# Deeper software pipeline for the output tail of the graph-attention kernel: later normalise, ELU, x-load and store stages, with three peeled rounds

A Trainium2 kernel in raw Bass, reviewed for correctness before it was run.

## The reference

~~~python
import numpy as np
import jax
import jax.numpy as jnp
def _softmax(x, axis=-1):
    return jax.nn.softmax(x, axis=axis)
def _gelu(x):
    return jax.nn.gelu(x, approximate=True)
def _silu(x):
    return jax.nn.silu(x)
def _sigmoid(x):
    return jax.nn.sigmoid(x)
def _layernorm(x, axis=-1, eps=1e-5):
    m = jnp.mean(x, axis=axis, keepdims=True)
    v = jnp.var(x, axis=axis, keepdims=True)
    return (x - m) / jnp.sqrt(v + eps)
def _scatter_add(tgt, idx, src, axis=0):
    return tgt.at[idx].add(src)
def _segment_sum(src, seg, n):
    return jax.ops.segment_sum(src, seg, n)
kernel_name = 'mk_adj_preln_d1_adj_64_7ad53e'
def setup_inputs(seed: int = 0):
    np.random.seed(seed)
    _w = jnp.asarray
    def _rec_inputs():
        import jax
        import jax.numpy as jnp
        _gk = jax.random.key(seed)
        x = -9.806e-05 + 1 * jax.random.normal(jax.random.fold_in(_gk, 1), (8192, 64), jnp.float32)
        _a = jax.random.bernoulli(jax.random.fold_in(_gk, 2), 0.000488281, (8192, 8192))
        _a = jnp.logical_or(_a, jnp.swapaxes(_a, -1, -2))
        _a = jnp.logical_or(_a, jnp.eye(8192, dtype=bool))
        adj = _a.astype(jnp.int32)
        return x, adj
    x, adj = _rec_inputs()
    def _L0_gnn_setup():
        import jax, jax.numpy as jnp
        import numpy as np
        ALPHA = 0.2
        NEG_BIG = -9000000000000000.0
        key = jax.random.key(seed)
        k1, k2, k3, k4, k5 = jax.random.split(key, 5)
        N, M, F_in, F_out = (8192, 8192, 64, 64)
        item_embs = jax.random.normal(k1, (N, F_in), dtype=jnp.float32)
        entity_embs = jax.random.normal(k2, (M, F_in), dtype=jnp.float32)
        adj = jax.random.randint(k3, (N, M), 0, 2, dtype=jnp.int32)
        W = jax.random.normal(k4, (F_in, F_out), dtype=jnp.float32)
        a = jax.random.normal(k5, (2 * F_out, 1), dtype=jnp.float32)
        return {'item_embs': item_embs, 'entity_embs': entity_embs, 'adj': adj, 'W': W, 'a': a}
    _L0_gnn_all = _L0_gnn_setup()
    _L0_gnn_in = {k: v for k, v in _L0_gnn_all.items() if k in ('entity_embs', 'W', 'a', )}
    del _L0_gnn_all
    return {
        "x": x,
        "adj": adj,
        "L0_gnn_entity_embs": _L0_gnn_in["entity_embs"],
        "L0_gnn_W": _L0_gnn_in["W"],
        "L0_gnn_a": _L0_gnn_in["a"],
    }
def reference(x, adj, L0_gnn_entity_embs, L0_gnn_W, L0_gnn_a):
    import jax
    import jax.numpy as jnp
    def _L0_gnn_ref(item_embs, entity_embs, adj, W, a):
        import jax, jax.numpy as jnp
        import numpy as np
        ALPHA = 0.2
        NEG_BIG = -9000000000000000.0
        F_out = W.shape[1]
        Wh = item_embs @ W
        We = entity_embs @ W
        a1 = a[:F_out, 0]
        a2 = a[F_out:, 0]
        scores = (Wh @ a1)[:, None] + (We @ a2)[None, :]
        e = jnp.where(scores > 0, scores, ALPHA * scores)
        e = jnp.where(adj > 0, e, NEG_BIG)
        attention = jax.nn.softmax(e, axis=1)
        entity_emb_weighted = attention @ entity_embs
        h_prime = entity_emb_weighted + item_embs
        return jax.nn.elu(h_prime)
    h = jnp.maximum(_layernorm(x, axis=-1), 0.0)
    x = x + _L0_gnn_ref(h, L0_gnn_entity_embs, adj, L0_gnn_W, L0_gnn_a)
    return x
_drawn_inputs = setup_inputs
def setup_inputs(seed=0):
    import zlib
    import numpy as np
    out = dict(_drawn_inputs(seed))
    spreads = {}
    factors = {}
    for name, (base, spread) in spreads.items():
        noise = np.random.default_rng([zlib.crc32(name.encode()), seed]).standard_normal(out[name].shape)
        drawn = base * np.exp(spread * noise) if base else spread * noise
        out[name] = jnp.asarray(drawn.astype(out[name].dtype))
    for name, factor in factors.items():
        out[name] = (out[name] * factor).astype(out[name].dtype)
    return out
~~~

## The kernel before

This version passed the check below.

~~~python
import concourse.bass as bass
from concourse import mybir
from contextlib import ExitStack
def graph_attention_kernel(nc, x, adj, entity, W, a, out):
    F32, BF16, I32 = mybir.dt.float32, mybir.dt.bfloat16, mybir.dt.int32
    ALU = mybir.AluOpType
    ACT = mybir.ActivationFunctionType
    AX = mybir.AxisListType
    P = nc.NUM_PARTITIONS
    N, F = x.shape
    M = entity.shape[0]
    NT = N // P
    NJ = M // P
    CH = 2048
    NC = M // CH
    BLK = 1024
    NB = M // BLK
    JB = BLK // P
    BPC = CH // BLK
    FA = F + 1
    BANK = 512
    SLOPE = 0.2
    UNIT = 2.0 ** -60
    EPS = 1e-5
    LOWEST = -3.0e38
    HUGE = 2.0 ** 40
    RING = 3
    ROUNDS = NT // RING
    PEELED = 2
    with ExitStack() as es:
        def sb(name, shape, dt=F32):
            return es.enter_context(nc.sbuf_tensor(name, shape, dt))
        def ps(name, shape):
            return es.enter_context(nc.psum_tensor(name, shape, F32))
        def sem(name):
            return es.enter_context(nc.semaphore(name))
        logits = sb("logits", [P, RING, M])
        adj_buf = sb("adj_buf", [P, 2, CH], I32)
        mask_buf = sb("mask_buf", [P, 2, CH], BF16)
        relu_buf = sb("relu_buf", [P, 2, CH])
        s2_rows = sb("s2_rows", [P, M])
        ent = sb("ent", [P, NJ, FA])
        weights = sb("weights", [P, 2, JB, P])
        ident = sb("ident", [P, P])
        w_sb = sb("w_sb", [F, F])
        wT_sb = sb("wT_sb", [F, F])
        a_sb = sb("a_sb", [F, 2])
        a_wide = sb("a_wide", [F, 2, P])
        u2_wide = sb("u2_wide", [F, P])
        u1_rows = sb("u1_rows", [P, 1, F])
        mean = sb("mean", [P, NT])
        var = sb("var", [P, NT])
        stats = sb("stats", [P, NT, 3])
        row = sb("row", [P, RING, 3])
        chunk_max = sb("chunk_max", [P, RING, NC])
        row_max = sb("row_max", [P, RING])
        row_lin = sb("row_lin", [P, RING])
        row_w = sb("row_w", [P, RING])
        row_bare = sb("row_bare", [P, RING])
        sumsT_sb = sb("sumsT_sb", [FA, P])
        inv_den = sb("inv_den", [P, 1])
        full_sums = sb("full_sums", [P, FA])
        ent_sum = sb("ent_sum", [P, FA])
        ones = sb("ones", [P, P])
        x_tile = sb("x_tile", [P, RING, F])
        h_tile = sb("h_tile", [P, RING, F])
        y_tile = sb("y_tile", [P, RING, F])
        neg_tile = sb("neg_tile", [P, RING, F])
        exp_tile = sb("exp_tile", [P, RING, F])
        out_tile = sb("out_tile", [P, RING, F])
        turned = ps("turned", [P, 2, JB, P])
        sumsT = ps("sumsT", [P, RING, BANK])
        sums = ps("sums", [P, BANK])
        x_all = logits[:, 2, 0:NT * F].rearrange("p (t f) -> p t f", f=F)
        tmp_all = logits[:, 2, NT * F:2 * NT * F].rearrange("p (t f) -> p t f", f=F)
        entT = logits[0:F, 1, :]
        s1x08, rstd, shift = stats[:, :, 0], stats[:, :, 1], stats[:, :, 2]
        wT_ps, u2_ps, u1_ps = sums[0:F, 0:F], sums[0:F, P:2 * P], sums[:, 2 * P:2 * P + F]
        ent_sum_ps = sums[:, 3 * P:3 * P + FA]
        params_here, ent_here, x_all_here = sem("params_here"), sem("ent_here"), sem("x_all_here")
        adj_here = [sem("adj_here0"), sem("adj_here1")]
        x_here = [sem(f"x_here{k}") for k in range(RING)]
        stored = [sem(f"stored{k}") for k in range(RING)]
        ident_step, ones_ready = sem("ident_step"), sem("ones_ready")
        wT_turned, wT_copied, wide_ready = sem("wT_turned"), sem("wT_copied"), sem("wide_ready")
        u_done, u_copied = sem("u_done"), sem("u_copied")
        entT_turned, entT_copied = sem("entT_turned"), sem("entT_copied")
        s2_done, s2_copied = sem("s2_done"), sem("s2_copied")
        ln_step, std_ready = sem("ln_step"), sem("std_ready")
        mask_ready = [sem("mask_ready0"), sem("mask_ready1")]
        z_ready, relu_ready = sem("z_ready"), sem("relu_ready")
        row_step, shifted = sem("row_step"), sem("shifted")
        block_turned, weights_ready = sem("block_turned"), sem("weights_ready")
        block_summed, sumsT_copied = sem("block_summed"), sem("sumsT_copied")
        sums_turned, y_step = sem("sums_turned"), sem("y_step")
        ent_summed, ent_sum_copied = sem("ent_summed"), sem("ent_sum_copied")
        h_ready, y_ready, neg_ready = sem("h_ready"), sem("y_ready"), sem("neg_ready")
        exp_ready, out_step = sem("exp_ready"), sem("out_step")
        block = es.enter_context(nc.Block())
        LN_STEPS = 11
        NS = M // BANK
        ROW_STEPS = 5
        OUT_STEPS = 4
        Y_STEPS = 2
        def periods(engine, body, last):
            for t in range(PEELED * RING):
                body(t, t % RING, t // RING)
            with engine.Fori(PEELED, ROUNDS, 1) as r:
                for k in range(RING):
                    body(r * RING + k, k, r)
            for t in range(ROUNDS * RING, last):
                body(t, t % RING, t // RING)
        def known_below(t, bound):
            return isinstance(t, int) and t < bound
        def in_range(t):
            return not isinstance(t, int) or 0 <= t < NT
        @block.sync
        def _(sp):
            sp.dma_start(w_sb[:, :], W[:, :]).then_inc(params_here, 16)
            for k in range(2):
                sp.dma_start(a_sb[:, k:k + 1], a[k * F:(k + 1) * F, :]).then_inc(params_here, 16)
            sp.dma_start(ent[:, :, 0:F], entity.rearrange("(c p) f -> p c f", p=P)).then_inc(ent_here, 16)
            sp.dma_start(x_all, x.rearrange("(t p) f -> p t f", p=P)).then_inc(x_all_here, 16)
            def load_tile(t, slot, r):
                for c in range(NC):
                    q = NC // 2 * t + c // 2
                    if not known_below(t, 1) or c >= 2:
                        sp.wait_ge(mask_ready[c % 2], q)
                    sp.dma_start(adj_buf[:, c % 2, :],
                                 adj[bass.ds(t * P, P), c * CH:(c + 1) * CH]).then_inc(adj_here[c % 2], 16)
            periods(sp, load_tile, NT)
        @block.gpsimd
        def _(pool):
            pool.memset(ent[:, :, F:FA], 1.0).then_inc(ones_ready, 1)
            pool.memset(ident[:, :], 0.0).then_inc(ident_step, 1)
            pool.wait_ge(ident_step, 1)
            pool.affine_select(out=ident[:, :], in_=ident[:, :], compare_op=ALU.not_equal, fill=1.0,
                               base=0, pattern=[[-1, P]], channel_multiplier=1).then_inc(ident_step, 1)
            pool.memset(ones[:, :], 1.0).then_inc(ones_ready, 1)
            pool.wait_ge(ones_ready, 2)
            def finish(t, slot, r):
                if not known_below(t, RING):
                    pool.wait_ge(stored[slot], 16 * r)
                pool.wait_ge(neg_ready, t + 1)
                pool.tensor_tensor(out_tile[:, slot, :], y_tile[:, slot, :], neg_tile[:, slot, :],
                                   ALU.add).then_inc(out_step, 1)
                pool.wait_ge(exp_ready, t + 1)
                pool.tensor_tensor(exp_tile[:, slot, :], exp_tile[:, slot, :], ones[:, 0:F],
                                   ALU.subtract).then_inc(out_step, 1)
                pool.wait_ge(out_step, OUT_STEPS * t + 2)
                pool.tensor_tensor(out_tile[:, slot, :], out_tile[:, slot, :], exp_tile[:, slot, :],
                                   ALU.add).then_inc(out_step, 1)
                pool.wait_ge(out_step, OUT_STEPS * t + 3)
                pool.tensor_tensor(out_tile[:, slot, :], out_tile[:, slot, :], x_tile[:, slot, :],
                                   ALU.add).then_inc(out_step, 1)
            periods(pool, finish, NT)
        @block.scalar
        def _(act):
            for q in range(NS):
                act.wait_ge(entT_turned, q + 1)
                nc.scalar.activation(entT[:, q * BANK:(q + 1) * BANK],
                                     turned[0:F, q % 2, 0:BANK // P, :], ACT.Copy).then_inc(entT_copied, 1)
            act.wait_ge(ent_summed, 1)
            nc.scalar.activation(ent_sum[:, :], ent_sum_ps, ACT.Copy).then_inc(ent_sum_copied, 1)
            act.wait_ge(ln_step, 6)
            nc.scalar.activation(rstd, var[:, :], ACT.Sqrt).then_inc(std_ready, 1)
            def make_relu(t, slot, c):
                n = NC * t + c
                act.wait_ge(z_ready, n + 1)
                if not known_below(t, 1) or c >= 2:
                    act.wait_ge(shifted, n - 1)
                act.wait_ge(row_step, ROW_STEPS * t + 1)
                nc.scalar.activation(relu_buf[:, c % 2, :], logits[:, slot, c * CH:(c + 1) * CH], ACT.Relu,
                                     bias=row[:, slot, 0:1], scale=4.0).then_inc(relu_ready, 1)
            def make_mask(t, c):
                q = NC // 2 * t + c // 2
                act.wait_ge(adj_here[c % 2], 16 * (q + 1))
                if not known_below(t, 1) or c >= 2:
                    act.wait_ge(z_ready, NC * t + c - 1)
                nc.scalar.activation(mask_buf[:, c % 2, :], adj_buf[:, c % 2, :], ACT.Relu, bias=1.0,
                                     scale=-1.0).then_inc(mask_ready[c % 2], 1)
            def make_weights(t, c):
                for b in range(c * BPC, (c + 1) * BPC):
                    act.wait_ge(block_turned, NB * t + b + 1)
                    if not known_below(t, 1) or b >= 2:
                        act.wait_ge(block_summed, NB * t + b - 1)
                    nc.scalar.activation(weights[:, b % 2, :, :], turned[:, b % 2, :, :],
                                         ACT.Exp).then_inc(weights_ready, 1)
            def make_h(t, slot, r):
                act.wait_ge(x_here[slot], 16 * (r + 1))
                if not known_below(t, RING):
                    act.wait_ge(y_ready, t - RING + 1)
                act.wait_ge(row_step, ROW_STEPS * t + 1)
                nc.scalar.activation(h_tile[:, slot, :], x_tile[:, slot, :], ACT.Relu,
                                     bias=row[:, slot, 2:3], scale=row[:, slot, 1:2]).then_inc(h_ready, 1)
            def make_neg(t, slot):
                act.wait_ge(y_ready, t + 1)
                if not known_below(t, RING):
                    act.wait_ge(out_step, OUT_STEPS * (t - RING + 1))
                nc.scalar.activation(neg_tile[:, slot, :], y_tile[:, slot, :], ACT.Relu,
                                     scale=-1.0).then_inc(neg_ready, 1)
            def make_exp(t, slot):
                act.wait_ge(neg_ready, t + 1)
                nc.scalar.activation(exp_tile[:, slot, :], neg_tile[:, slot, :], ACT.Exp,
                                     scale=-1.0).then_inc(exp_ready, 1)
            def load_x(t, slot):
                if not known_below(t, RING):
                    act.wait_ge(out_step, OUT_STEPS * (t - RING + 1))
                act.dma_start(x_tile[:, slot, :], x[bass.ds(t * P, P), :]).then_inc(x_here[slot], 16)
            def store_out(t, slot):
                act.wait_ge(out_step, OUT_STEPS * (t + 1))
                act.dma_start(out[bass.ds(t * P, P), :], out_tile[:, slot, :]).then_inc(stored[slot], 16)
            def period(t, slot, r):
                before = (slot - 1) % RING
                for c in range(NC):
                    if in_range(t - 1):
                        make_relu(t - 1, before, c)
                    if c == 0 and in_range(t - 4):
                        store_out(t - 4, before)
                    if c == 1 and in_range(t):
                        make_mask(t, 3)
                    if c == 3 and in_range(t + 1):
                        make_mask(t + 1, 1)
                    if c == 0 and in_range(t - 2):
                        make_weights(t - 2, NC - 1)
                    if c > 0 and in_range(t - 1):
                        make_weights(t - 1, c - 1)
                    if c == 1 and in_range(t - 3):
                        make_neg(t - 3, slot)
                    if c == 2 and in_range(t - 3):
                        make_exp(t - 3, slot)
                    if c == 2 and in_range(t - 1):
                        make_h(t - 1, before, r if slot else r - 1)
                    if c == 3 and in_range(t):
                        load_x(t, slot)
            make_mask(0, 1)
            periods(act, period, NT + 4)
            for slot in range(RING):
                act.wait_ge(stored[slot], 16 * len(range(slot, NT, RING)))
        @block.vector
        def _(dve):
            dve.wait_ge(params_here, 48)
            for k in range(2):
                dve.tensor_copy(a_wide[:, k, :], a_sb[:, k:k + 1].to_broadcast([F, P])).then_inc(wide_ready, 1)
            dve.wait_ge(wT_turned, 1)
            dve.tensor_copy(wT_sb[:, :], wT_ps).then_inc(wT_copied, 1)
            dve.wait_ge(u_done, 2)
            dve.tensor_copy(u2_wide[:, :], u2_ps).then_inc(u_copied, 1)
            dve.tensor_copy(u1_rows[:, 0, :], u1_ps).then_inc(u_copied, 1)
            def wide(col):
                return col.rearrange("p (t o) -> p t o", o=1).to_broadcast([P, NT, F])
            dve.wait_ge(x_all_here, 16)
            dve.tensor_reduce(mean[:, :], x_all, AX.X, ALU.add).then_inc(ln_step, 1)
            dve.wait_ge(ln_step, 1)
            dve.tensor_scalar(mean[:, :], mean[:, :], 1.0 / F, None, ALU.mult).then_inc(ln_step, 1)
            dve.wait_ge(ln_step, 2)
            dve.tensor_tensor(x_all, x_all, wide(mean[:, :]), ALU.subtract).then_inc(ln_step, 1)
            dve.wait_ge(ln_step, 3)
            dve.tensor_tensor(tmp_all, x_all, x_all, ALU.mult).then_inc(ln_step, 1)
            dve.wait_ge(ln_step, 4)
            dve.tensor_reduce(var[:, :], tmp_all, AX.X, ALU.add).then_inc(ln_step, 1)
            dve.wait_ge(ln_step, 5)
            dve.tensor_scalar(var[:, :], var[:, :], 1.0 / F, EPS, ALU.mult, ALU.add).then_inc(ln_step, 1)
            for q in range(NS):
                dve.wait_ge(s2_done, q + 1)
                dve.tensor_scalar(s2_rows[:, q * BANK:(q + 1) * BANK], sumsT[:, q % RING, :], UNIT, None,
                                  ALU.mult).then_inc(s2_copied, 1)
            dve.wait_ge(std_ready, 1)
            dve.reciprocal(rstd, rstd).then_inc(ln_step, 1)
            dve.wait_ge(ln_step, 7)
            dve.scalar_tensor_tensor(out=shift, in0=mean[:, :], scalar=-1.0, in1=rstd,
                                     op0=ALU.mult, op1=ALU.mult)
            dve.tensor_tensor(tmp_all, x_all, wide(rstd), ALU.mult).then_inc(ln_step, 1)
            dve.wait_ge(ln_step, 8)
            dve.wait_ge(u_copied, 2)
            dve.scalar_tensor_tensor(out=tmp_all, in0=tmp_all, scalar=0.0,
                                     in1=u1_rows[:, :, :].to_broadcast([P, NT, F]),
                                     op0=ALU.max, op1=ALU.mult).then_inc(ln_step, 1)
            dve.wait_ge(ln_step, 9)
            dve.tensor_reduce(s1x08, tmp_all, AX.X, ALU.add).then_inc(ln_step, 1)
            dve.wait_ge(ln_step, 10)
            dve.tensor_scalar(s1x08, s1x08, 1.0 - SLOPE, None, ALU.mult).then_inc(ln_step, 1)
            dve.wait_ge(ln_step, 11)
            def make_mask(t, c):
                q = NC // 2 * t + c // 2
                dve.wait_ge(adj_here[c % 2], 16 * (q + 1))
                if not known_below(t, 1) or c >= 2:
                    dve.wait_ge(z_ready, NC * t + c - 1)
                dve.tensor_scalar(mask_buf[:, c % 2, :], adj_buf[:, c % 2, :], 0.0, None,
                                  ALU.is_le).then_inc(mask_ready[c % 2], 1)
            def await_z(t, c):
                dve.wait_ge(mask_ready[c % 2], NC // 2 * t + c // 2 + 1)
                if not known_below(t, RING):
                    dve.wait_ge(block_turned, NB * (t - RING) + BPC * (c + 1))
            def make_z(t, slot, c):
                cols = slice(c * CH, (c + 1) * CH)
                dve.tensor_tensor_reduce(out=logits[:, slot, cols], in0=s2_rows[:, cols],
                                         in1=mask_buf[:, c % 2, :], scale=SLOPE / UNIT, scalar=LOWEST,
                                         op0=ALU.subtract, op1=ALU.max,
                                         accum_out=chunk_max[:, slot, c:c + 1]).then_inc(z_ready, 1)
            def row_a(t, slot):
                if not known_below(t, RING):
                    dve.wait_ge(h_ready, t - RING + 1)
                dve.tensor_copy(row[:, slot, :], stats[:, bass.ds(t, 1), :].squeeze(1)).then_inc(row_step, 1)
                dve.wait_ge(z_ready, NC * (t + 1))
                dve.tensor_reduce(row_max[:, slot:slot + 1], chunk_max[:, slot, :], AX.X,
                                  ALU.max).then_inc(row_step, 1)
            def row_b(t, slot):
                dve.wait_ge(row_step, ROW_STEPS * t + 2)
                dve.tensor_scalar(row_lin[:, slot:slot + 1], row_max[:, slot:slot + 1], 4.0,
                                  row[:, slot, 0:1], ALU.mult, ALU.add).then_inc(row_step, 1)
                dve.tensor_scalar(row_bare[:, slot:slot + 1], row_max[:, slot:slot + 1], -0.5 * SLOPE / UNIT,
                                  HUGE, ALU.is_le, ALU.mult).then_inc(row_step, 1)
            def row_c(t, slot):
                dve.wait_ge(row_step, ROW_STEPS * t + 4)
                dve.scalar_tensor_tensor(out=row_w[:, slot:slot + 1], in0=row_lin[:, slot:slot + 1], scalar=0.0,
                                         in1=row_max[:, slot:slot + 1], op0=ALU.max,
                                         op1=ALU.add).then_inc(row_step, 1)
            def shift_logits(t, slot, c):
                dve.wait_ge(row_step, ROW_STEPS * (t + 1))
                dve.wait_ge(relu_ready, NC * t + c + 1)
                cols = slice(c * CH, (c + 1) * CH)
                dve.scalar_tensor_tensor(out=logits[:, slot, cols], in0=logits[:, slot, cols],
                                         scalar=row_w[:, slot:slot + 1], in1=relu_buf[:, c % 2, :],
                                         op0=ALU.subtract, op1=ALU.add).then_inc(shifted, 1)
            def copy_sums(t, slot):
                dve.wait_ge(block_summed, NB * (t + 1))
                if not known_below(t, 1):
                    dve.wait_ge(sums_turned, t)
                dve.tensor_copy(sumsT_sb[:, :], sumsT[0:FA, slot, 0:P]).then_inc(sumsT_copied, 1)
            def y_a(t, slot):
                dve.wait_ge(sums_turned, t + 1)
                dve.scalar_tensor_tensor(out=full_sums[:, :], in0=ent_sum[:, :], scalar=row_bare[:, slot:slot + 1],
                                         in1=sums[:, 0:FA], op0=ALU.mult, op1=ALU.add).then_inc(y_step, 1)
            def y_b(t):
                dve.wait_ge(y_step, Y_STEPS * t + 1)
                dve.reciprocal(inv_den[:, :], full_sums[:, F:FA]).then_inc(y_step, 1)
            def y_c(t, slot):
                dve.wait_ge(y_step, Y_STEPS * t + 2)
                dve.wait_ge(h_ready, t + 1)
                if not known_below(t, RING):
                    dve.wait_ge(out_step, OUT_STEPS * (t - RING + 1))
                dve.scalar_tensor_tensor(out=y_tile[:, slot, :], in0=full_sums[:, 0:F], scalar=inv_den[:, :],
                                         in1=h_tile[:, slot, :], op0=ALU.mult, op1=ALU.add).then_inc(y_ready, 1)
            def period(t, slot, r):
                before, older = (slot - 1) % RING, (slot - 2) % RING
                for c in range(NC):
                    if in_range(t):
                        if c == 3 and in_range(t + 1):
                            make_mask(t + 1, 0)
                        make_z(t, slot, c)
                    if c == 0 and in_range(t - 1):
                        row_b(t - 1, before)
                    if c == 0 and in_range(t):
                        make_mask(t, 2)
                    if c == 0 and in_range(t - 1):
                        row_c(t - 1, before)
                    if c == 1 and in_range(t - 2):
                        copy_sums(t - 2, older)
                    if c == 3 and in_range(t - 2):
                        y_b(t - 2)
                    if c < NC - 1 and in_range(t):
                        await_z(t, c + 1)
                    if c == NC - 1 and in_range(t + 1):
                        await_z(t + 1, 0)
                    if in_range(t - 1):
                        shift_logits(t - 1, before, c)
                    if c == 2 and in_range(t - 2):
                        y_a(t - 2, older)
                    if c == 3 and in_range(t - 2):
                        y_c(t - 2, older)
                if in_range(t):
                    row_a(t, slot)
            make_mask(0, 0)
            await_z(0, 0)
            dve.wait_ge(ent_sum_copied, 1)
            periods(dve, period, NT + 2)
        @block.tensor
        def _(pe):
            pe.wait_ge(params_here, 48)
            pe.wait_ge(ident_step, 2)
            pe.transpose(wT_ps, w_sb[:, :], ident[0:F, 0:F]).then_inc(wT_turned, 1)
            pe.wait_ge(ent_here, 16)
            pe.wait_ge(wide_ready, 2)
            pe.wait_ge(wT_copied, 1)
            pe.matmul(u2_ps, wT_sb[:, :], a_wide[:, 1, :], start=True, stop=True).then_inc(u_done, 1)
            pe.matmul(u1_ps, a_wide[:, 0, :], wT_sb[:, :], start=True, stop=True).then_inc(u_done, 1)
            def turn_entities(q):
                if q >= 2:
                    pe.wait_ge(entT_copied, q - 1)
                for k in range(BANK // P):
                    last = pe.transpose(turned[0:F, q % 2, k, :], ent[:, q * (BANK // P) + k, 0:F], ident[:, :])
                last.then_inc(entT_turned, 1)
            turn_entities(0)
            pe.wait_ge(u_copied, 1)
            for q in range(NS):
                if q + 1 < NS:
                    turn_entities(q + 1)
                pe.wait_ge(entT_copied, q + 1)
                if q >= RING:
                    pe.wait_ge(s2_copied, q - RING + 1)
                pe.matmul(sumsT[:, q % RING, :], u2_wide[:, :], entT[:, q * BANK:(q + 1) * BANK],
                          start=True, stop=True).then_inc(s2_done, 1)
            pe.wait_ge(u_copied, 2)
            pe.wait_ge(ones_ready, 2)
            for g in range(NJ):
                last = pe.matmul(ent_sum_ps, ones[:, :], ent[:, g, :], start=(g == 0), stop=(g == NJ - 1))
            last.then_inc(ent_summed, 1)
            pe.wait_ge(s2_copied, NS)
            def turn_block(t, slot, b):
                pe.wait_ge(shifted, NC * t + b // BPC + 1)
                if not known_below(t, 1) or b >= 2:
                    pe.wait_ge(weights_ready, NB * t + b - 1)
                for k in range(JB):
                    j = b * BLK + k * P
                    last = pe.transpose(turned[:, b % 2, k, :], logits[:, slot, j:j + P], ident[:, :])
                last.then_inc(block_turned, 1)
            def sum_block(t, slot, b):
                pe.wait_ge(weights_ready, NB * t + b + 1)
                if b == 0 and not known_below(t, RING):
                    pe.wait_ge(sumsT_copied, t - RING + 1)
                for k in range(JB):
                    g = b * JB + k
                    last = pe.matmul(sumsT[0:FA, slot, 0:P], ent[:, g, :], weights[:, b % 2, k, :],
                                     start=(g == 0), stop=(g == NJ - 1))
                last.then_inc(block_summed, 1)
            def turn_back(t):
                pe.wait_ge(sumsT_copied, t + 1)
                if not known_below(t, 1):
                    pe.wait_ge(y_step, Y_STEPS * t - 1)
                pe.transpose(sums[:, 0:FA], sumsT_sb[:, :], ident[0:FA, 0:FA]).then_inc(sums_turned, 1)
            def period(t, slot, r):
                if in_range(t):
                    turn_block(t, slot, 0)
                for b in range(NB):
                    if in_range(t):
                        if b + 1 < NB:
                            turn_block(t, slot, b + 1)
                        sum_block(t, slot, b)
                    if b == 3 and in_range(t - 1):
                        turn_back(t - 1)
            periods(pe, period, NT + 1)
_INS = ['x', 'adj', 'L0_gnn_entity_embs', 'L0_gnn_W', 'L0_gnn_a']
def kernel(**inputs):
    import numpy as _np
    import concourse.bacc as _bacc
    from concourse import mybir as _mybir
    from concourse.bass_utils import run_bass_kernel_spmd as _run
    nc = _bacc.Bacc("TRN2", target_bir_lowering=False, num_devices=1)
    arrays, args = {}, []
    for name in _INS:
        v = _np.ascontiguousarray(inputs[name])
        arrays[f"in_{name}"] = v
        args.append(nc.dram_tensor(f"in_{name}", v.shape, _mybir.dt.from_np(v.dtype), kind="ExternalInput").ap())
    args.append(nc.dram_tensor("out_0", inputs['x'].shape, _mybir.dt.float32, kind="ExternalOutput").ap())
    graph_attention_kernel(nc, *args)
    r = _run(nc, [arrays], core_ids=[0])
    return r.results[0]["out_0"]
~~~

## The change

The normalisation, ELU and store of each 128-row tile move one period later, so that DVE and ACT rarely stall on PE's final summing and transposing of that tile. DVE runs `y_a`, `y_b` and `y_c` for tile t-3 inside period t, ACT runs `make_neg` and `make_exp` for t-4, and the store goes out for t-5. The `x` load and `make_h` also move one period later, so the three-slot rings still suffice. PE turns the sums back after block 6 instead of block 3, and a third peeled round keeps early-tile special cases out of the dynamic loop.

~~~diff
--- before.py
+++ after.py
@@ -25,9 +25,9 @@
     LOWEST = -3.0e38
     HUGE = 2.0 ** 40
     RING = 3
     ROUNDS = NT // RING
-    PEELED = 2
+    PEELED = 3
     with ExitStack() as es:
         def sb(name, shape, dt=F32):
             return es.enter_context(nc.sbuf_tensor(name, shape, dt))
         def ps(name, shape):
@@ -210,32 +210,32 @@
             def store_out(t, slot):
                 act.wait_ge(out_step, OUT_STEPS * (t + 1))
                 act.dma_start(out[bass.ds(t * P, P), :], out_tile[:, slot, :]).then_inc(stored[slot], 16)
             def period(t, slot, r):
-                before = (slot - 1) % RING
+                before, older = (slot - 1) % RING, (slot - 2) % RING
                 for c in range(NC):
                     if in_range(t - 1):
                         make_relu(t - 1, before, c)
-                    if c == 0 and in_range(t - 4):
-                        store_out(t - 4, before)
+                    if c == 0 and in_range(t - 5):
+                        store_out(t - 5, older)
                     if c == 1 and in_range(t):
                         make_mask(t, 3)
                     if c == 3 and in_range(t + 1):
                         make_mask(t + 1, 1)
                     if c == 0 and in_range(t - 2):
                         make_weights(t - 2, NC - 1)
                     if c > 0 and in_range(t - 1):
                         make_weights(t - 1, c - 1)
-                    if c == 1 and in_range(t - 3):
-                        make_neg(t - 3, slot)
-                    if c == 2 and in_range(t - 3):
-                        make_exp(t - 3, slot)
-                    if c == 2 and in_range(t - 1):
-                        make_h(t - 1, before, r if slot else r - 1)
-                    if c == 3 and in_range(t):
-                        load_x(t, slot)
+                    if c == 1 and in_range(t - 4):
+                        make_neg(t - 4, before)
+                    if c == 2 and in_range(t - 4):
+                        make_exp(t - 4, before)
+                    if c == 2 and in_range(t - 2):
+                        make_h(t - 2, older, r if slot > 1 else r - 1)
+                    if c == 3 and in_range(t - 1):
+                        load_x(t - 1, before)
             make_mask(0, 1)
-            periods(act, period, NT + 4)
+            periods(act, period, NT + 5)
             for slot in range(RING):
                 act.wait_ge(stored[slot], 16 * len(range(slot, NT, RING)))
         @block.vector
         def _(dve):
@@ -329,8 +329,10 @@
                     dve.wait_ge(sums_turned, t)
                 dve.tensor_copy(sumsT_sb[:, :], sumsT[0:FA, slot, 0:P]).then_inc(sumsT_copied, 1)
             def y_a(t, slot):
                 dve.wait_ge(sums_turned, t + 1)
+                if not known_below(t, 1):
+                    dve.wait_ge(y_ready, t)
                 dve.scalar_tensor_tensor(out=full_sums[:, :], in0=ent_sum[:, :], scalar=row_bare[:, slot:slot + 1],
                                          in1=sums[:, 0:FA], op0=ALU.mult, op1=ALU.add).then_inc(y_step, 1)
             def y_b(t):
                 dve.wait_ge(y_step, Y_STEPS * t + 1)
@@ -354,28 +356,28 @@
                     if c == 0 and in_range(t):
                         make_mask(t, 2)
                     if c == 0 and in_range(t - 1):
                         row_c(t - 1, before)
-                    if c == 1 and in_range(t - 2):
+                    if c == 2 and in_range(t - 2):
                         copy_sums(t - 2, older)
-                    if c == 3 and in_range(t - 2):
-                        y_b(t - 2)
+                    if c == 2 and in_range(t - 3):
+                        y_b(t - 3)
                     if c < NC - 1 and in_range(t):
                         await_z(t, c + 1)
                     if c == NC - 1 and in_range(t + 1):
                         await_z(t + 1, 0)
                     if in_range(t - 1):
                         shift_logits(t - 1, before, c)
-                    if c == 2 and in_range(t - 2):
-                        y_a(t - 2, older)
-                    if c == 3 and in_range(t - 2):
-                        y_c(t - 2, older)
+                    if c == 1 and in_range(t - 3):
+                        y_a(t - 3, slot)
+                    if c == 2 and in_range(t - 3):
+                        y_c(t - 3, slot)
                 if in_range(t):
                     row_a(t, slot)
             make_mask(0, 0)
             await_z(0, 0)
             dve.wait_ge(ent_sum_copied, 1)
-            periods(dve, period, NT + 2)
+            periods(dve, period, NT + 3)
         @block.tensor
         def _(pe):
             pe.wait_ge(params_here, 48)
             pe.wait_ge(ident_step, 2)
@@ -436,9 +438,9 @@
                     if in_range(t):
                         if b + 1 < NB:
                             turn_block(t, slot, b + 1)
                         sum_block(t, slot, b)
-                    if b == 3 and in_range(t - 1):
+                    if b == 6 and in_range(t - 1):
                         turn_back(t - 1)
             periods(pe, period, NT + 1)
 _INS = ['x', 'adj', 'L0_gnn_entity_embs', 'L0_gnn_W', 'L0_gnn_a']
 def kernel(**inputs):
~~~

## The check

The check is the build for the chip, then a run in the instruction-level simulator with its race detector on. The run must end, and the outputs must be finite and agree with the reference within bounds. The ways it can end:

A. it passes
B. a data race: two accesses to the same memory (SBUF, PSUM or DRAM) that nothing orders, a PSUM bank conflict among them
C. a semaphore race: a wait that different increments can meet, or an increment or clear that is not ordered with a wait and can change what the wait sees
D. deadlock or hang: instructions wait on each other for ever, whether the build finds the cycle, the simulator stops, or the run times out
E. NaN or inf turns up in an output or on the way
F. wrong values: finite, but they differ from the reference by more than the check allows
G. a read of memory that was never written or still holds another tile's data, or an access out of bounds
H. the build refuses the kernel: no space, an operand or instruction that the hardware rules do not allow, or a check of the builder such as low-precision accumulation
I. the chip stops the program with an error

## The review, before the run

Constants: NT=64, RING=3, NC=4, NB=8, ROUNDS=21. Peeled tiles are 0..8, the loop covers 9..62, and the tail starts at 63.

**Slots and rounds**
- `store_out(t - 5, older)`: (t-5)%3 equals (slot-2)%3. Safe.
- `make_neg`/`make_exp(t - 4, before)`, `load_x(t - 1, before)` and `y_a`/`y_c(t - 3, slot)` all match modulo 3.
- `make_h(t - 2, older, r if slot > 1 else r - 1)`: only slot 2 keeps t-2 in the same round. Tile 62 (t=64, r=21) gets 20 and tile 63 (t=65) gets 21. Safe.
- In the loop the lowest index is t-5=4 and the highest is t+1=63. No symbolic index leaves range, and no wait value is negative.

**Deadlock (most doubtful: `turn_back` at `b == 6`)**
- `turn_back(t-1)` follows `sum_block(t,6)`, so it needs `make_weights(t,3)` in ACT period t+2, c=0.
- Shifted to DVE period t, `y_a(t-3)` at c=1 needs ACT period t, c=0.
- That ACT step needs `row_a(t-1)` and earlier shifts. It also needs Pool's `finish(t-5)`, whose exp was made in ACT period t-1. Nothing there lies after `y_a(t-3)` on DVE.
- `copy_sums(t-2)` (DVE period t, c=2) needs `sum_block(t-2,7)`, which follows `turn_back(t-3)` on PE. That turn-back needs `copy_sums(t-3)` and `y_a(t-4)`, both in DVE period t-1. No cycle.
- `load_x(t-1)` waits for `finish(t-4)`. Its neg and exp come at c=1 and c=2 of the same ACT period, before the load at c=3.
- `row_a(t)` waits `h_ready >= t-2`, given by `make_h(t-3)` in ACT period t-1. The `x` load for it was issued in period t-2.

**Buffer reuse**
- `full_sums`, `inv_den`: the new `dve.wait_ge(y_ready, t)` in `y_a` puts `y_c(t-1)` first. `y_b` and `y_c` wait on `y_step` 2t+1 and 2t+2.
- `row_bare`: now read in period t+3, c=1. `row_b(t+3)` rewrites the slot in period t+4, after `y_b` has waited for that `y_a`. Safe by one period.
- `row`: `row_a` still waits on `h_ready` for the tile three back, so the later `make_h` is covered.
- `sums` bank: `turn_back(t)` waits `y_step >= 2t-1`, which is `y_a(t-1)`; `y_a(t)` waits `sums_turned >= t+1`. PE and DVE never overlap there. The prologue's ACT read is ordered through `ent_sum_copied`, DVE and `sumsT_copied`.
- `sumsT_sb`: `copy_sums(t)` waits `sums_turned >= t`.
- `sumsT` slot: `sum_block(t,0)` waits `sumsT_copied >= t-2`.
- `h_tile`: `make_h(t)` waits `y_ready >= t-2`.
- `x_tile`, `y_tile`, `neg_tile`, `exp_tile`: reuse waits for `out_step >= 4(t-2)`, the whole of `finish(t-3)`. That finish itself followed `neg_ready` and `exp_ready`. `make_exp` relies on the `make_neg` wait that precedes it on ACT.
- `out_tile`: Pool waits `stored[slot] >= 16*r` before writing.

**Semaphores**
- `x_here[slot]` and `stored[slot]` each have one DMA in flight. `make_h(t-3)` has waited for the older load, and `finish(t)` for the older store.
- `y_step`, `y_ready` and `out_step` each have one incrementing engine.

**Tail**
- ACT runs to period 68, so tile 63 is stored and `make_neg(63)` falls in period 67.
- DVE runs to 66, giving `y_c(63)`. PE runs to 64, giving `turn_back(63)`, which needs only `copy_sums(63)` (DVE 65, c=2) and `y_a(62)` (DVE 65, c=1).
- Final waits are 22, 21 and 21 stores times 16, which match.

**Build and numerics**
- Shapes, dtypes and arithmetic are unchanged. PSUM still uses 4+3+1=8 banks, and SBUF does not grow. The symbolic expressions are of the kind already used.

Least trusted place: the PE/DVE/ACT loop through `turn_back`, `y_a` and `make_weights`. Traced in the steady state and at both ends, it closes without a cycle.

Chances: A 92%, B 3%, C 1%, D 2%, E 0.3%, F 0.7%, G 0.3%, H 0.5%, I 0.2%.
Forecast: A.

## The result

The version passed the check.

## An earlier try

An earlier version of this change failed with a data race:

~~~text
RaceCondition: Single-core race (core 0)
WRITE(full_sums) without proper synchronization with prior op READ(full_sums) which is DVE instruction #1502, but this WRITE is only synchronized with DVE instructions through #1501.
Prior Instruction I-2312 : DVE TensorScalarPtr wait:S[out_step]>=240 out=[dt.float32@y_tile_set+128:[[192, 128], [1, 64]]] in=[dt.float32@full_sums_set:[[65, 128], [1, 64]], dt.float32@inv_den_set:[[1, 128], [1, 1]], dt.float32@h_tile_set+128:[[192, 128], [1, 64]]] op0=AluOpType.mult reverse0=False op1=AluOpType.add reverse1=False apply_transpose=False is_tensor_scalar_addr=False is_scalar_tensor_tensor=True is_tensor_tensor_scan=False negate_second_output=False  update:S[y_ready]++1
Current Instruction I-2314 : DVE TensorScalarPtr wait:S[sums_turned]>=64 out=[dt.float32@full_sums_set:[[65, 128], [1, 65]]] in=[dt.float32@ent_sum_set:[[65, 128], [1, 65]], dt.float32@row_bare_set:[[3, 128], [1, 1]], dt.float32@sums_set:[[512, 128], [1, 65]]] op0=AluOpType.mult reverse0=False op1=AluOpType.add reverse1=False apply_transpose=False is_tensor_scalar_addr=False is_scalar_tensor_tensor=True is_tensor_tensor_scan=False negate_second_output=False  update:S[y_step]++1
~~~

From that version to this one:

~~~diff
--- before.py
+++ after.py
@@ -330,6 +330,8 @@
                 dve.tensor_copy(sumsT_sb[:, :], sumsT[0:FA, slot, 0:P]).then_inc(sumsT_copied, 1)
             def y_a(t, slot):
                 dve.wait_ge(sums_turned, t + 1)
+                if not known_below(t, 1):
+                    dve.wait_ge(y_ready, t)
                 dve.scalar_tensor_tensor(out=full_sums[:, :], in0=ent_sum[:, :], scalar=row_bare[:, slot:slot + 1],
                                          in1=sums[:, 0:FA], op0=ALU.mult, op1=ALU.add).then_inc(y_step, 1)
             def y_b(t):
~~~

## Which parts matter

Each of these was run through the same check:

- the change without its part at lines 29 to 29 (from `PEELED = 2`) of the kernel before: passed the check
- the change without its part at lines 333 to 361 (from `dve.scalar_tensor_tensor(out=full_sums[:, :], in0=ent_sum[:, :], scala`) of the kernel before: deadlocked ("DeadlockException: Deadlock detected! / simulate(): machine quiescent with 19 timeline(s) still parked — deadlock: /   core 0 I-1578: parked on SemWait { wait: SyncWait { sync_type: semaphore, id: 135, ant_name: Some("y_step"), wait_mode: sem_ge_imm, wait_value: Some(1), wait_reg: None }, receive_overhead_ns: 7 }")

## Why

**`full_sums`, the risky place.** `y_a(t)` overwrites `full_sums` and `y_c(t-1)` reads it. Both are DVE instructions, and the race report shows that code order alone does not count as ordering.

The kernel before ran `copy_sums(63)` in DVE period 65, c=1, after `y_c(62)` in period 64, c=3. `y_a(63)` waits for `turn_back(63)`, which waits for `copy_sums(63)`, so `y_c(62)` was covered on the way.

The change removes that cover. In period 65 at c=2 the order is now `copy_sums(63)`, `y_b(62)`, `y_c(62)`. Period 66, c=1 then runs `y_a(63)`.

For earlier tiles other waits still order the pair. `turn_back(t-1)` follows `sum_block(t,6)` on PE. By then `turn_block(t,6)` has waited for `shifted` to reach 4t+4. That last shift of tile t stands after `y_c(t-2)` on DVE, so `sums_turned` covers `y_c(t-2)` before `y_a(t-1)`. In most periods `row_b`'s wait on `row_step` covers it too.

Both are missing for tile 63. PE period 64 has no blocks, and DVE has no rows left.

The earlier try failed exactly there. Its `out_step>=240` is 4·(62-2), which is `y_c(62)`. Its `sums_turned>=64` is `y_a(63)`. Synchronisation "only ... through #1501" fits `y_b(62)`, the instruction whose `y_step` increment `y_c(62)` awaits.

The only difference from that try is `dve.wait_ge(y_ready, t)` in `y_a`. Only `y_c` increments `y_ready`, once per tile, so value t means `y_c(t-1)` has finished. For t=63 that wait does the work; by the count above it is redundant for the other tiles.

**Order of the DVE stages.** In code order, `y_a(t-3)` stands at c=1, then `y_b(t-3)` and `y_c(t-3)` at c=2. The waits on `y_step` for 2t+1 and 2t+2 therefore point backwards.

The run without lines 333 to 361 shows the slip. Without that part the `y_ready` wait is missing and `copy_sums` and `y_b` stand in their old places, while `y_a` and `y_c` keep their new ones. `y_b(0)` then stands in DVE period 2, c=3, and waits for `y_step` 1. Its only source, `y_a(0)`, stands later on the same engine, in period 3, c=1, so DVE can never reach it.

The printed park is on `y_step` at 1. The message names no engine. PE's `turn_back(1)` also waits for that value, but first for `sumsT_copied` at 2, which `copy_sums(1)` gives in DVE period 3, past the stuck `y_b(0)`; so the park fits `y_b(0)`.

**PSUM bank of `sums`.** `turn_back(t)` waits for `y_step` at 2t-1, which is `y_a(t-1)`. `y_a(t)` waits for `sums_turned` at t+1. Writer and reader alternate.

**Ring buffers on ACT and Pool.** Each later stage keeps its slot modulo 3, and reuse waits still count whole tiles: `out_step` at 4(t-2), `y_ready` at t-2, `stored[slot]` at 16r. The round passed to `make_h` for t-2 is right as `r if slot > 1 else r - 1`. With the old `r if slot else r - 1`, slot 1 would ask for one load too many; not run.

**`PEELED = 3`.** The run with 2 passed, so it is not needed to pass this check. With 2 the loop starts at t=6. The oldest index is then 1, and the smallest affected wait is `make_neg(2)`, at 0.

**Not settled.** No run isolates `b == 6` in `turn_back`, or the ACT shifts. No timing is shown, so any gain from the deeper pipeline is unmeasured.

## On a chip

The race detector reports missing ordering; whether the earlier try would have given wrong numbers on silicon is not shown. The Trainium skill's VectorE page says the drain after a Vector op does not make a same-engine read-after-write safe, but it gives no measurement for the write-after-read on `full_sums`. No chip run or timing is shown for this version.

## The review in hindsight

The forecast of A was right. The step that decided it was on `full_sums`: "the new `dve.wait_ge(y_ready, t)` in `y_a` puts `y_c(t-1)` first." The earlier try, which lacks just that wait, raced on that buffer.

The review places `y_a` at c=1 and lists the `y_step` waits of `y_b` and `y_c`; the deadlocked run breaks the stage order that those waits need.

One thin spot: the review stated the ordering for all tiles and did not ask where the wait is needed. Its tail section lists `turn_back(63)` as needing "only `copy_sums(63)` (DVE 65, c=2) and `y_a(62)` (DVE 65, c=1)". Both stand before `y_c(62)` in DVE order, so that line already showed that `sums_turned` does not cover `y_c(62)` for tile 63. The review named the PE/DVE/ACT loop as least trusted, while the earlier try broke in the drain.

## What to carry to other kernels

When pipeline stages move to a later period, check each single-buffered scratch tensor for its next write against its last read, even on one engine. An ordering that came by way of another engine can vanish when two stages swap places. Repeat the check in the drain periods, where the waits of absent stages no longer help: here only the last tile was left unordered. Move a chain of stages as a whole, since a stage left in its old place can wait for an increment that stands later on its own engine.
